# A change to a kernel

A Trainium2 kernel in Tile for eight cores. Each change is traced through the code before it is run; then its result is given, and at the end why.

## The inputs

From the reference program:

~~~python
kernel_name = 'mk_conv_attn_hybrid_d2_conv_nchw2048_r4_cdaf0f'
~~~

The reference program's inputs, by name, type and shape, before any split over the cores:

~~~text
x: bfloat16 [8, 512, 16, 16]
L0_conv_cfc_w: bfloat16 [512, 3]
L0_conv_bn_w: bfloat16 [512]
L0_conv_bn_b: bfloat16 [512]
L1_attn_w_q: bfloat16 [512, 512]
L1_attn_w_k: bfloat16 [512, 512]
L1_attn_w_v: bfloat16 [512, 512]
L1_attn_w_o: bfloat16 [512, 512]
L1_ffn_gate_w: bfloat16 [8, 512]
L1_ffn_wg: bfloat16 [8, 512, 256]
L1_ffn_wu: bfloat16 [8, 512, 256]
L1_ffn_wd: bfloat16 [8, 256, 512]
L1_ffn_sg: bfloat16 [512, 512]
L1_ffn_su: bfloat16 [512, 512]
L1_ffn_sd: bfloat16 [512, 512]
~~~

## The kernel

This version passes the check below.

~~~python
import numpy as np
import concourse.bass as bass
from concourse import mybir
from concourse.replica_groups import PhysicalAddress, get_dma_mask_from_physical, logical_to_physical_core_id
F32 = mybir.dt.float32
BF16 = mybir.dt.bfloat16
F16 = mybir.dt.float16
F32R = mybir.dt.float32r
ALU = mybir.AluOpType
ACT = mybir.ActivationFunctionType
AX = mybir.AxisListType
NT = 32
GRID = np.round(0.5 * np.sinh(np.linspace(-1, 1, NT + 1) * np.arcsinh(130.0)) * 64) / 64
SC = float(1.0 / np.sqrt(32.0) / 30.0)
BIG = 1e12
ORDER = """
    mask.0.1 mask.0.3 mask.0.0 mask.0.2 avp woe avb t1.0.2 avh M.0 t1.0.3 M.1 t1.1.0 msb.1 t1.0.0 t1.0.1 cb.0.0
    q.0.0 sq.0.0 cb.0.1 sq.0.1 vm.0 t1.1.1 t1.1.2 k.0.0 ve.0 rc.0 t1.1.3 c1.1 q.0.1 sq.1.0 rw.0 rr.0 eq.0 k.0.1
    ek.0 msb.0 v.0.0 v.0.1 sq.1.1 vm.1 ve.1 rc.1 s.0.0.0 m.0.0.1 ev.0 t.0.0.0 n.0.0.1 rw.1 rr.1 xn.1.0 t.0.0.1
    x.0.1 bc.0.1 n.0.0.0 m.0.0.3 x.0.3 bc.0.3 n.0.0.3 xn.1.1 m.0.0.0 x.0.0 q.1.0 n.0.0.2 q.1.1 bcc.0.3 bcc.0.1
    sub.0.1 e.0.1 bc.0.0 sel.0.1 m.0.0.2 x.0.2 bc.0.2 k.1.0 sub.0.3 eq.1 e.0.3 sel.0.3 bcc.0.0 sub.0.0 e.0.0
    bcc.0.2 sel.0.0 sub.0.2 e.0.2 s.1.0.0 m.1.0.1 t.1.0.1 n.1.0.2 k.1.1 m.1.0.3 pv.0.0 ek.1 sel.0.2 nr.0.0
    n.1.0.3 pv.0.1 nr.0.1 t.1.1.1 n.1.1.2 tra.0 aT.0 m.1.0.0 s.1.1.0 t.1.1.0 m.1.0.2 n.1.1.3 n.1.1.0 n.1.1.1
    m.1.1.2 m.1.1.3 y.1.1 x.1.1 wo.0 c1.0 c2.0.0 sq2.0.0 c2.0.1 sq2.0.1 v.1.0 m.1.1.0 v.1.1 ev.1 bc.1.2 v2.0
    ve2.0 rc2.0 m.1.1.1 y.1.0 t.1.0.0 wr.0 c2b.0 rw2.0 tl.0.1 tl.0.0 bcc.1.2 sub.1.2 bc.1.3 bcc.1.3 sub.1.3
    x.1.0 c2l.0 n.1.0.1 bc.1.1 n.1.0.0 bc.1.0 bcc.1.0 sub.1.0 e.1.2 sel.1.2 mr.0 bcc.1.1 e.1.0 sub.1.1 x2.0
    up.0.0 th.0.0 e.1.1 lg.0 ra.0 ex.0 up.0.4 u.0.4 th.0.4 up.0.3 up.0.6 u.0.6 th.0.6 a.0.0 h.0.0 rb.0 a.0.6
    b.0.6 a.0.4 b.0.4 e.1.3 sel.1.0 sel.1.1 up.0.5 u.0.5 pv.1.0 nr.1.0 sel.1.3 ct.0 cc.0 up.0.9 pv.1.1 nr.1.1
    th.0.5 a.0.5 b.0.5 u.0.3 th.0.9 th.0.3 a.0.3 u.0.9 a.0.9 b.0.9 b.0.3 cd.0 cw.0 h.0.6 up.0.7 u.0.7 th.0.7
    a.0.7 tra.1 aT.1 up.0.1 th.0.1 a.0.1 wo.1 c2.1.1 sq2.1.1 Y0 up.0.8 u.0.8 c2.1.0 sq2.1.0 b.0.7 dn.0.0 h.0.4
    v2.1 ve2.1 rc2.1 up.0.2 u.0.2 dn.0.6 rw2.1 h.0.5 h.0.1 c2b.1 c2l.1 dn.0.5 lg.1 th.0.8 a.0.8 dn.0.4 b.0.8
    th.0.2 a.0.2 tl.1.0 tl.1.1 uu.1.8 ug.1.8 ra.1 ex.1 b.0.2 h.0.3 h.0.7 th.1.8 rb.1 h.0.8 a.1.8 u.1.8 b.1.8
    h.0.2 wr.1 mr.1 ug.1.3 h.0.9 th.1.3 ct.1 ug.1.6 th.1.6 ug.1.9 th.1.9 uu.1.9 cc.1 u.1.9 dn.0.8 a.1.9 b.1.9
    uu.1.3 u.1.3 dn.0.7 uu.1.7 u.1.7 ug.1.7 a.1.3 cd.1 b.1.3 dn.0.9 th.1.7 a.1.7 cw.1 h.1.3 h.1.8 h.1.9 a.1.6
    dn.0.1 uu.1.2 ug.1.2 b.1.7 dn.0.3 dn.0.2 mine0 send0 th.1.2 a.1.2 h.1.7 u.1.2 b.1.2 ug.1.4 th.1.4 uu.1.6
    ug.1.5 u.1.6 b.1.6 h.1.6 th.1.5 a.1.5 uu.1.4 u.1.4 Y1.0 a.1.4 b.1.4 ug.1.0 uu.1.5 ug.1.1 uu.1.0 dn.1.0.6
    Y1.1 th.1.0 uu.1.1 h.1.4 dn.1.0.4 a.1.0 th.1.1 u.1.5 b.1.5 h.1.5 dn.1.0.5 dn.1.0.7 h.1.2 a.1.1 h.1.0
    dn.1.0.9 dn.1.0.3 dn.1.0.8 Y1.2 h.1.1 dn.1.0.0 dn.1.0.2 x2.1 dn.1.0.1 fin.0 dn.1.1.7 dn.1.1.8 dn.1.1.3 Y1.3
    dn.1.1.9 dn.1.1.5 dn.1.1.6 dn.1.1.2 dn.1.1.0 dn.1.1.1 dn.1.1.4 dn.1.2.4 dn.1.2.0 dn.1.2.2 dn.1.2.7 dn.1.2.6
    dn.1.2.3 fin.1 dn.1.2.9 dn.1.2.5 dn.1.2.8 dn.1.2.1 dn.1.3.7 fin.2 dn.1.3.0 dn.1.3.2 dn.1.3.1 dn.1.3.4
    dn.1.3.5 dn.1.3.8 dn.1.3.6 dn.1.3.9 dn.1.3.3 fin.3
"""
MODE = {
    "t1.0.2": 2, "t1.0.3": 2, "t1.1.0": 2, "sq.0.1": 1, "t1.1.2": 2, "t1.1.3": 1, "c1.1": 1, "bcc.1.2": 1,
    "sub.1.2": 1, "bcc.1.0": 1, "sub.1.0": 1, "bcc.1.1": 1, "sub.1.1": 1, "b.0.3": 1, "b.0.8": 1, "sq2.1.0": 1,
    "c2l.1": 1, "h.0.3": 1, "h.0.7": 1, "b.1.8": 1, "h.0.2": 1, "cc.1": 1, "b.1.9": 1, "b.1.3": 1, "b.1.7": 1,
    "h.1.3": 1, "h.1.8": 1, "b.1.2": 1, "h.1.6": 1, "h.1.2": 1, "x2.1": 1
}
TAG = {
    "pto": 1, "pM0": 1, "pq0": 1, "pk0": 1, "pv0": 1, "pvm0": 2, "prw0": 2, "pts000": 1, "pts001": 2, "pts002":
    1, "pts003": 2, "pbc03": 1, "pO01": 2, "ptr0": 2, "pW0": 1, "pwr0": 2, "pv20": 2, "plg0": 1, "pct0": 1,
    "pY": 2, "pu00": 1, "pu01": 1, "pu09": 2, "pM1": 2, "pvm1": 2, "prw1": 1, "pk1": 1, "pv1": 1, "pst100": 1,
    "pst102": 1, "pts100": 1, "pts102": 2, "pts110": 1, "pts111": 2, "pts113": 1, "pbc11": 1, "pbc12": 1,
    "pO10": 1, "pO11": 1, "ptr1": 1, "pwr1": 1, "pv21": 1, "prx1": 1, "plg1": 1, "pct1": 1, "pug0": 2, "puu0":
    1, "puu1": 1, "puu3": 1, "puu4": 1, "pug5": 1, "puu5": 1, "puu6": 1, "pug7": 1, "puu7": 1, "puu8": 1,
    "puu9": 1, "pY12": 2, "pY13": 1
}
def input_shard_spec():
    return {"x": (("core_a", "core_b", "hbm"), None, None, None)}
def _const_table():
    w = np.diff(GRID)
    first = lambda a: np.concatenate([a[:1], np.diff(a), [0.0]])
    dT = np.concatenate([GRID[:1], np.diff(GRID)])
    dT[-1] = 0.0
    j = np.arange(NT + 1)
    one = np.ones(NT + 1)
    rows = [GRID, dT, first(NT / w), first(w / NT), j, j / NT, j / NT**2, one, one / NT, one / NT**2]
    rows = np.repeat(np.concatenate(rows + [[-0.5]]).reshape(1, -1), 128, 0)
    return rows.astype(np.float32)
def kernel(tc, ins, outs):
    nc = tc.nc
    out = outs[0]
    tab = _const_table()
    NC_ = tab.shape[1]
    V, G, A, PE = nc.vector, nc.gpsimd, nc.scalar, nc.tensor
    with (
        tc.sbuf_pool(name="sb", bufs=1) as sb,
        tc.sbuf_pool(name="moe", bufs=4) as mp,
        tc.psum_pool(name="ps", bufs=1) as ps,
        tc.tile_pool(name="dr", bufs=1, space=bass.MemoryType.DRAM) as dr,
        tc.manual_schedule(
            engines={
                mybir.EngineType.PE,
                mybir.EngineType.Activation,
                mybir.EngineType.DVE,
                mybir.EngineType.Pool,
                mybir.EngineType.SP,
            }
        ),
    ):
        _cnt = [0]
        def T(shape, dt, name):
            return sb.tile(shape, dt, name=name)
        def PP(tag="a", bufs=4, dt=F32):
            _cnt[0] += 1
            n = 512 if dt == F32 else 1024
            return ps.tile([128, n], dt, name=f"p{tag}{_cnt[0]}", tag=tag, bufs=bufs)
        def GU(dt=F32):
            return PP("gu", 3, dt)
        xt = T([128, 4, 256], BF16, "xt")
        xv = ins["x"].rearrange("b (p k) h w -> p (b k) (h w)", k=4)
        nc.sync.dma_start(out=xt[:, 0:2, :], in_=xv[:, 0:2, :])
        nc.scalar.dma_start(out=xt[:, 2:4, :], in_=xv[:, 2:4, :])
        ct = T([128, NC_], F32, "ct")
        nc.sync.dma_start(out=ct[:], in_=nc.inline_tensor(tab, name="ctab")[:, :])
        wnat = {}
        wna = [sb.tile([128, 2, 2048], BF16, name=f"wna{i}", tag=f"wn{i}") for i in range(2)]
        for n in ("q", "k", "v"):
            wnat[n] = wna["qkv".index(n) // 2][:, "qkv".index(n) % 2, :].rearrange("p (g i) -> p g i", g=4)
            nc.sync.dma_start(out=wnat[n], in_=ins["L1_attn_w_" + n].rearrange("(g p) i -> p g i", p=128))
        cw3 = T([128, 4, 3], BF16, "cw3")
        nc.sync.dma_start(out=cw3[:], in_=ins["L0_conv_cfc_w"].rearrange("(p k) j -> p k j", k=4))
        bnw = T([128, 4], BF16, "bnw")
        bnb = T([128, 4], BF16, "bnb")
        nc.sync.dma_start(out=bnw[:], in_=ins["L0_conv_bn_w"].rearrange("(p k) -> p k", k=4))
        nc.sync.dma_start(out=bnb[:], in_=ins["L0_conv_bn_b"].rearrange("(p k) -> p k", k=4))
        wnat["o"] = wna[1][:, 1, :].rearrange("p (g i) -> p g i", g=4)
        nc.sync.dma_start(out=wnat["o"], in_=ins["L1_attn_w_o"].rearrange("(p k) i -> p k i", k=4))
        gwn = T([8, 512], BF16, "gwn")
        nc.sync.dma_start(out=gwn[:], in_=ins["L1_ffn_gate_w"][:, :])
        sgu = {}
        for n in ("sg", "su"):
            sgu[n] = T([128, 4, 512], BF16, n)
            nc.sync.dma_start(out=sgu[n][:], in_=ins["L1_ffn_" + n].rearrange("(p k) i -> p k i", k=4))
        sd = T([128, 4, 512], BF16, "sd")
        nc.sync.dma_start(out=sd[:], in_=ins["L1_ffn_sd"].rearrange("(t p) h -> p t h", p=128))
        wg, wu, wd = [], [], []
        for e in range(8):
            wg.append(T([128, 4, 256], BF16, f"wg{e}"))
            wu.append(T([128, 4, 256], BF16, f"wu{e}"))
            wd.append(T([128, 2, 512], BF16, f"wd{e}"))
            nc.sync.dma_start(out=wg[e][:], in_=ins["L1_ffn_wg"][e].rearrange("(p k) i -> p k i", k=4))
            nc.sync.dma_start(out=wu[e][:], in_=ins["L1_ffn_wu"][e].rearrange("(p k) i -> p k i", k=4))
            nc.sync.dma_start(out=wd[e][:], in_=ins["L1_ffn_wd"][e].rearrange("(t p) h -> p t h", p=128))
        pid = nc.sync.partition_id()
        thr0, dT, dI, dW, j0, j1, j2, o0, o1, o2 = [ct[:, i * (NT + 1) : (i + 1) * (NT + 1)] for i in range(10)]
        mhalf = ct[:, 10 * (NT + 1) : 10 * (NT + 1) + 1]
        warm = T([128, 1], F32, "warm")
        G.memset(warm[:], 0.0)
        A.activation(warm[:], warm[:], ACT.Sqrt)
        onesb = T([128, 128], BF16, "onesb")
        G.memset(onesb[:], 1.0)
        identf = T([128, 128], F32, "identf")
        G.memset(identf[:], 1.0)
        G.affine_select(identf[:], identf[:], [[-1, 128]], ALU.is_equal, 0.0, base=0, channel_multiplier=1)
        ident = identf[:]
        bdt = T([128, 32, 4], F32, "bdt")
        G.memset(bdt[:], 1.0 / 4096.0)
        G.affine_select(bdt[:], bdt[:], [[-4, 32], [0, 4]], ALU.is_ge, 0.0, base=0, channel_multiplier=1)
        G.affine_select(bdt[:], bdt[:], [[4, 32], [0, 4]], ALU.is_ge, 0.0, base=3, channel_multiplier=-1)
        bd = bdt[:].rearrange("p a b -> p (a b)")
        identb = T([128, 128], BF16, "identb")
        G.tensor_copy(identb[:], ident)
        onesm = T([128, 128], BF16, "onesm")
        G.memset(onesm[:], 1.0 / 512.0)
        maskb = T([128, 128], BF16, "maskb")
        G.memset(maskb[:], 0.0)
        G.affine_select(maskb[:], maskb[:], [[-1, 128]], ALU.is_ge, -1e30, base=0, channel_multiplier=1)
        vaug = [T([128, 16, 33], BF16, f"va{i}") for i in range(2)]
        for i in range(2):
            G.memset(vaug[i][:, :, 32:33], 1.0)
        def dummy(n):
            d = PP("y", 1)
            for _ in range(n):
                PE.matmul(d[:, 0:128], lhsT=onesb[:], rhs=onesb[:], start=True, stop=True, skip_group_check=True)
        st = T([128, 2, 4], F32, "st")
        U01 = T([128, 2, 4], F32, "U01")
        U = T([128, 3, 4], F32, "U")
        junk = T([128, 256], BF16, "junk")
        junkv = T([128, 256], BF16, "junkv")
        for k in range(3):
            A.activation(junk[:], xt[:, k, :], ACT.Square, accum_out=st[:, 1, k : k + 1])
        for h in range(2):
            V.tensor_reduce(
                out=st[:, 0, 2 * h : 2 * h + 2], in_=xt[:, 2 * h : 2 * h + 2, :], axis=AX.X, op=ALU.add
            )
        V.scalar_tensor_tensor(
            junkv[:], xt[:, 3, :], 1.0, xt[:, 3, :], ALU.mult, ALU.mult, accum_out=st[:, 1, 3:4]
        )
        V.tensor_reduce(out=U01[:, 1, 0:2], in_=xt[:, 0:2, :], axis=AX.X, op=ALU.max)
        gst = PP()
        PE.matmul(gst[:, 0:8], lhsT=bd, rhs=st[:].rearrange("p a k -> p (a k)"), start=True, stop=True)
        pw = T([128, 5], F32, "pw")
        cv = T([128, 4], F32, "cv")
        V.scalar_tensor_tensor(cv[:], st[:, 0, :], -1.0 / 256.0, st[:, 0, :], ALU.mult, ALU.mult)
        gs = T([128, 2], F32, "gs")
        V.tensor_reduce(out=gs[:], in_=gst[:, 0:8].rearrange("p (a k) -> p a k", a=2), axis=AX.X, op=ALU.add)
        gm = gs[:, 0:1]
        ngm = T([128, 1], F32, "ngm")
        V.tensor_reduce(out=ngm[:], in_=gst[:, 0:4], axis=AX.X, op=ALU.add, negate=True)
        V.tensor_tensor(cv[:], st[:, 1, :], cv[:], ALU.add)
        gv = T([128, 1], F32, "gv")
        V.scalar_tensor_tensor(gv[:], ngm[:], gm, gs[:, 1:2], ALU.mult, ALU.add)
        V.tensor_scalar(pw[:, 0:4], cv[:], 1.0 / 255.0, 0.0, ALU.mult, ALU.max)
        V.tensor_scalar(pw[:, 4:5], gv[:], 0.0, 1e-5, ALU.max, ALU.add)
        pr = T([128, 5], F32, "pr")
        A.activation(pr[:], pw[:], ACT.Sqrt)
        A.activation(warm[:], warm[:], ACT.Tanh)
        V.tensor_scalar(U01[:, 0, :], st[:, 0, :], 1.0 / 256.0, None, ALU.mult)
        V.tensor_reduce(out=U01[:, 1, 2:4], in_=xt[:, 2:4, :], axis=AX.X, op=ALU.max)
        rst = T([128, 1], F32, "rst")
        V.reciprocal(rst[:], pr[:, 4:5])
        cstd = pr[:, 0:4]
        rstd = rst[:]
        V.tensor_scalar(U[:, 0:2, :], U01[:], gm, rstd, ALU.subtract, ALU.mult)
        V.tensor_scalar(U[:, 2, :], cstd, rstd, None, ALU.mult)
        hr = T([128, 6], F32, "hr")
        G.tensor_scalar(hr[:, 0:1], rstd, 0.5, 0.0, ALU.mult, ALU.add)
        G.tensor_scalar(hr[:, 1:2], rstd, 0.5, 1.0, ALU.mult, ALU.add)
        G.tensor_tensor(hr[:, 2:3], hr[:, 0:1], ngm[:], ALU.mult)
        G.tensor_scalar(hr[:, 3:6], hr[:, 0:3], 1.0 / 512.0, 0.0, ALU.mult, ALU.add)
        cwb3 = T([128, 3, 4], F32, "cwb3")
        bns = T([128, 4], F32, "bns")
        G.tensor_scalar(bns[:], bnw[:], float(1.0 / np.sqrt(1.0 + 1e-5)), 0.0, ALU.mult, ALU.add)
        G.tensor_tensor(
            cwb3[:], cw3[:].rearrange("p k j -> p j k"), bns[:].unsqueeze(1).to_broadcast([128, 3, 4]), ALU.mult
        )
        gz = T([128, 4, 4, 4], F32, "gz")
        G.memset(gz[:], 0.0)
        G.tensor_copy(gz[:, 3, 3, :], bnb[:])
        mT4 = T([128, 4, 128], BF16, "mT4")
        G.memset(mT4[:], 0.0)
        for jj in range(4):
            sl = mT4[32 * jj : 32 * jj + 32, :, :]
            G.affine_select(sl, sl, [[-32, 4], [1, 128]], ALU.is_ge, -1e30, base=0, channel_multiplier=-1)
        cwn = T([128, 3, 3, 4], F32, "cwn")
        for n, f in enumerate((-1.0, 3.0, -3.0)):
            G.tensor_scalar(cwn[:, n, :, :], cwb3[:], f, 0.0, ALU.mult, ALU.add)
        wT = {n: T([128, 4, 512], BF16, "wT" + n) for n in "qkv"}
        woT = T([128, 4, 512], BF16, "woT")
        wos = T([128, 4], F32, "wos")
        womb = T([128, 4], BF16, "womb")
        gateT = T([128, 4, 8], BF16, "gateT")
        def tr_qkv(n, kk):
            pt = GU(BF16)
            for k2 in range(2):
                for g in range(4):
                    PE.transpose(
                        pt[:, k2 * 512 + g * 128 : k2 * 512 + (g + 1) * 128],
                        wnat[n][:, g, kk * 2 + k2 :: 4],
                        identb[:],
                    )
            A.copy(wT[n][:, 2 * kk : 2 * kk + 2, :], pt[:])
        woe = []
        def tr_o(gg):
            pt = GU(BF16)
            for g2 in range(2):
                g = gg * 2 + g2
                for k in range(4):
                    PE.transpose(
                        pt[:, g2 * 512 + k * 128 : g2 * 512 + (k + 1) * 128],
                        wnat["o"][:, k, g * 128 : (g + 1) * 128],
                        identb[:],
                    )
            if gg == 1:
                woe.append(pt)
                return
            for g2 in range(2):
                g = gg * 2 + g2
                A.activation(
                    woT[:, g, :], pt[:, g2 * 512 : (g2 + 1) * 512], ACT.Identity, bias=wos[:, g : g + 1]
                )
        def tr_gate():
            pt = GU(BF16)
            for k in range(4):
                PE.transpose(pt[:, k * 8 : (k + 1) * 8], gwn[:, k::4], identb[0:8, 0:8])
            A.copy(gateT[:], pt[:, 0:32])
        def wo_mean():
            wp = PP()
            for g in range(4):
                for k in range(4):
                    PE.matmul(
                        wp[:, g : g + 1],
                        lhsT=wnat["o"][:, k, g * 128 : (g + 1) * 128],
                        rhs=onesm[:, 0:1],
                        start=k == 0,
                        stop=k == 3,
                    )
            A.activation(wos[:], wp[:, 0:4], ACT.Copy, scale=-1.0)
            A.copy(womb[:], wp[:, 0:4])
        tr_qkv("q", 0)
        tr_qkv("q", 1)
        fill = [
            [lambda: tr_qkv("k", 0), lambda: tr_qkv("k", 1)],
            [lambda: tr_qkv("v", 0)],
            [wo_mean, lambda: tr_qkv("v", 1)],
            [lambda: tr_o(0)],
        ]
        nd = [1, 6, 6, 2]
        Uf = U[:].rearrange("p j k -> p (j k)")
        def compare(r, v, sub, thr):
            n = thr.shape[-1]
            cmpt = T([128, 12, n], BF16, f"cmpt{r}")
            cnt = PP()
            for lo, hi in ((0, 8), (8, 12)):
                a = v[:, lo:hi].unsqueeze(2).to_broadcast([128, hi - lo, n])
                b = thr.unsqueeze(1).to_broadcast([128, hi - lo, n])
                if sub is None:
                    V.tensor_tensor(cmpt[:, lo:hi, :], a, b, ALU.is_le)
                else:
                    V.scalar_tensor_tensor(cmpt[:, lo:hi, :], a, sub, b, ALU.subtract, ALU.is_le)
                for c in range(lo, hi):
                    PE.matmul(cnt[:, 0:n], lhsT=onesb[:], rhs=cmpt[:, c, :], start=c == 0, stop=c == 11)
            for f in fill[r]:
                f()
            dummy(nd[r])
            return cnt
        def below(cnt, table, name):
            n = table.shape[-1]
            o = T([128, 1], F32, name)
            jk = T([128, NT + 1], F32, name + "j")
            V.scalar_tensor_tensor(jk[:, 0:n], cnt[:, 0:n], 767.5, table, ALU.is_lt, ALU.mult, accum_out=o[:])
            return o
        cnt = compare(0, Uf, None, thr0)
        lw = below(cnt, dW, "lw")
        lt = below(cnt, dT, "lt")
        thr1 = T([128, NT], F32, "thr1")
        V.tensor_scalar(thr1[:], j0[:, 1:], lw[:], None, ALU.mult)
        li = below(cnt, dI, "li")
        cnt = compare(1, Uf, lt[:], thr1[:])
        w3 = T([128, 1], F32, "w3")
        G.tensor_tensor(w3[:], lw[:], lw[:], ALU.mult)
        G.tensor_tensor(w3[:], w3[:], lw[:], ALU.mult)
        cws = T([128, 3, 12], F32, "cws")
        G.tensor_scalar(cws[:], cwn[:].rearrange("p n j k -> p n (j k)"), w3[:], 0.0, ALU.mult, ALU.add)
        G.tensor_copy(gz[:, 0, 0:3, :], cws[:, 0, :].rearrange("p (j k) -> p j k", k=4))
        cw3s = T([128, 12], F32, "cw3s")
        G.tensor_scalar(cw3s[:], cws[:, 0, :], -1.0, 0.0, ALU.mult, ALU.add)
        v1 = T([128, 12], F32, "v1")
        V.tensor_scalar(v1[:], Uf, lt[:], li[:], ALU.subtract, ALU.mult)
        m1 = below(cnt, o0[:, 1:], "m1")
        cnt = compare(2, v1[:], m1[:], j1[:, 1:])
        v2 = T([128, 12], F32, "v2")
        V.tensor_scalar(v2[:], v1[:], m1[:], None, ALU.subtract)
        m2 = below(cnt, o1[:, 1:], "m2")
        cnt = compare(3, v2[:], m2[:], j2)
        vt = T([128, 12], F32, "vt")
        V.tensor_scalar(vt[:], v2[:], m2[:], None, ALU.subtract)
        v = vt[:]
        vsq = T([128, 12], F32, "vsq")
        V.tensor_tensor(vsq[:], v, v, ALU.mult)
        m3 = below(cnt, o2, "m3")
        ab = T([128, 2, 12], F32, "ab")
        V.tensor_scalar(ab[:, 0, :], v, m3[:], -BIG, ALU.is_gt, ALU.mult)
        V.tensor_scalar(ab[:, 1, :], v, m3[:], -BIG, ALU.is_le, ALU.mult)
        V.tensor_tensor(ab[:, 0, :], ab[:, 0, :], v, ALU.add)
        V.tensor_tensor(ab[:, 1, :], ab[:, 1, :], v, ALU.subtract)
        abm = T([128, 2], F32, "abm")
        V.tensor_reduce(out=abm[:], in_=ab[:], axis=AX.X, op=ALU.max)
        abp = PP()
        for i in range(2):
            PE.matmul(
                abp[:, i * 128 : (i + 1) * 128],
                lhsT=abm[:, i : i + 1].to_broadcast([128, 128]),
                rhs=ident,
                start=True,
                stop=True,
            )
        tr_gate()
        tr_o(1)
        sel = T([128, 1], F32, "sel")
        mk = T([128, NT + 1], F32, "mk")
        V.tensor_scalar(mk[:], cnt[:, 0 : NT + 1], 768.0, 0.0, ALU.is_equal, ALU.add, accum_out=sel[:])
        gj = lambda n: gz[:, n, 0:3, :].rearrange("p j k -> p (j k)")
        V.tensor_tensor(gj(1), cws[:, 1, :], v, ALU.mult)
        V.tensor_scalar(sel[:], sel[:], 1.0, -0.5, ALU.min, ALU.mult)
        V.tensor_tensor(gj(2), cws[:, 2, :], vsq[:], ALU.mult)
        V.tensor_tensor(vsq[:], vsq[:], v, ALU.mult)
        V.tensor_tensor(gj(3), cw3s[:], vsq[:], ALU.mult)
        AB = T([128, 2], F32, "AB")
        V.tensor_reduce(out=AB[:], in_=abp[:, 0:256].rearrange("p (a t) -> p a t", a=2), axis=AX.X, op=ALU.max)
        S = T([128, 4, 4], F32, "S")
        V.tensor_reduce(out=S[:], in_=gz[:].rearrange("p n j k -> p n k j"), axis=AX.X, op=ALU.add)
        dab = T([128, 1], F32, "dab")
        V.tensor_scalar(dab[:], AB[:, 0:1], AB[:, 1:2], sel[:], ALU.add, ALU.mult)
        med = T([128, 1], F32, "med")
        V.tensor_tensor(med[:], AB[:, 0:1], dab[:], ALU.add)
        z = T([128, 3, 4], F32, "z")
        V.scalar_tensor_tensor(z[:, 0, :], S[:, 0, :], med[:], S[:, 1, :], ALU.mult, ALU.add)
        V.scalar_tensor_tensor(z[:, 1, :], z[:, 0, :], med[:], S[:, 2, :], ALU.mult, ALU.add)
        V.scalar_tensor_tensor(z[:, 2, :], z[:, 1, :], med[:], S[:, 3, :], ALU.mult, ALU.add)
        th = T([128, 4], F32, "th")
        A.activation(th[:], z[:, 2, :], ACT.Tanh, scale=0.5)
        avb = T([128, 2, 4], F32, "avb")
        avh = T([128, 2, 4], BF16, "avh")
        avs = T([128, 1], BF16, "avs")
        two = range(2)
        t1f = [T([128, 4, 128], F32, f"t1f{i}") for i in two]
        c1f = [T([128, 4, 128], F32, f"c1f{i}") for i in two]
        msb = [T([128, 128], F32, f"msb{i}") for i in two]
        cb1 = [[T([128, 2, 128], BF16, f"c1b{i}{h}") for h in two] for i in two]
        sq1 = [T([128, 4, 128], BF16, f"sq1{i}") for i in two]
        sq2 = sq1
        c2b = T([128, 4, 128], BF16, "c2b")
        c2l = T([128, 4, 128], BF16, "c2l")
        qT = [T([128, 4, 128], BF16, f"qT{i}") for i in two]
        kT = [T([128, 4, 128], BF16, f"kT{i}") for i in two]
        rr = [T([128, 128], F32, f"rr{i}") for i in two]
        mx = [T([128, i + 1, 16], F32, f"mx{i}") for i in two]
        tt = [sb.tile([128, i + 1, 16, 128], F16, name=f"tt{i}") for i in two]
        tm = [T([128, 16], BF16, f"tm{i}") for i in two]
        P = [T([128, i + 1, 16, 128], BF16, f"P{i}") for i in two]
        an = [T([128, 4, 4, 32], BF16, f"an{i}") for i in two]
        aT = [T([128, 4, 128], BF16, f"aT{i}") for i in two]
        rs = [T([128, 16], F32, f"rs{i}") for i in two]
        c2f = [T([128, 4, 128], F32, f"c2f{i}") for i in two]
        tl = [T([128, 4, 128], BF16, f"tl{i}") for i in two]
        cw = [T([128, 128], BF16, f"cw{i}") for i in two]
        for i in two:
            G.memset(cw[i][:], 0.0)
        cwT = [T([8, 128], BF16, f"cwT{i}") for i in two]
        cwd = [dr.tile([8, 128], BF16, name=f"cwd{i}") for i in two]
        cwb = [T([128, 8, 128], BF16, f"cwb{i}") for i in two]
        x2 = [T([128, 4, 128], F32, f"x2{i}") for i in two]
        mr = [T([128, 128], F32, f"mr{i}") for i in two]
        mine0 = T([128, 4, 128], BF16, "mine0")
        mine1 = [T([128, 128], BF16, f"mine1{k}") for k in range(4)]
        every0t = sb.tile([128, 4, 8, 128], BF16, name="every0", tag="wn0")
        every0 = [every0t[:, k, :, :] for k in range(4)]
        every1t = sb.tile([128, 4, 8, 128], BF16, name="every1", tag="wn1")
        every1 = [every1t[:, k, :, :] for k in range(4)]
        smalls = {}
        def S1(name, n=1):
            smalls[name] = T([128, n], F32, name.replace(".", "_"))
            return smalls[name]
        ov = out.rearrange("r (p k) h w -> p r k (h w)", k=4)
        GW = [
            (
                lambda k, it, s=s: sgu["sg"][:, k, (2 * s + it) * 128 : (2 * s + it + 1) * 128],
                lambda k, it, s=s: sgu["su"][:, k, (2 * s + it) * 128 : (2 * s + it + 1) * 128],
                lambda it, k, s=s: sd[:, 2 * s + it, k::4],
            )
            for s in two
        ] + [
            (
                lambda k, it, e=e: wg[e][:, k, it * 128 : (it + 1) * 128],
                lambda k, it, e=e: wu[e][:, k, it * 128 : (it + 1) * 128],
                lambda it, k, e=e: wd[e][:, it, k::4],
            )
            for e in range(8)
        ]
        pt = {}
        bufs_of = [("a", 4), ("gu", 3), ("y", 1)]
        def Q(name, dt=F32):
            pt[name] = PP(*bufs_of[TAG.get(name, 0)], dt=dt)
            return pt[name]
        def g4(t):
            return t[:].rearrange("p (g t) -> p g t", g=4)
        def row4(ap, n=4):
            return ap.unsqueeze(1).to_broadcast([128, n, 128])
        def mm(o, l, r, a, z):
            PE.matmul(o, lhsT=l, rhs=r, start=a, stop=z, skip_group_check=True)
        eng = lambda name, table: table[MODE.get(name, 0)]
        def op_avh():
            V.tensor_scalar(avh[:, 0, :], th[:], hr[:, 3:4], hr[:, 4:5], ALU.mult, ALU.add)
            V.scalar_tensor_tensor(
                avh[:, 1, :], th[:], 1.0, hr[:, 5:6].to_broadcast([128, 4]), ALU.add, ALU.mult, accum_out=avs[:]
            )
        def op_avb():
            V.tensor_scalar(avb[:, 1, :], th[:], 1.0, hr[:, 2:3], ALU.add, ALU.mult)
        def op_avp():
            G.tensor_scalar(avb[:, 0, :], th[:], hr[:, 0:1], hr[:, 1:2], ALU.mult, ALU.add)
        def op_woe():
            for g in (2, 3):
                A.activation(
                    woT[:, g, :], woe[0][:, (g - 2) * 512 : (g - 1) * 512], ACT.Identity, bias=wos[:, g : g + 1]
                )
        def op_t1(i, k):
            sl = slice(i * 128, (i + 1) * 128)
            a_, b_ = avb[:, 0, k : k + 1], avb[:, 1, k : k + 1]
            if MODE.get(f"t1.{i}.{k}", 0) != 1:
                eng(f"t1.{i}.{k}", (V, A, G)).tensor_scalar(t1f[i][:, k, :], xt[:, k, sl], a_, b_, ALU.mult, ALU.add)
            else:
                A.activation(t1f[i][:, k, :], xt[:, k, sl], ACT.Identity, scale=a_, bias=b_)
        def op_M(i):
            M = Q(f"pM{i}")
            for k in range(4):
                mm(
                    M[:, 0:128],
                    avh[:, 0, k : k + 1].to_broadcast([128, 128]),
                    xt[:, k, i * 128 : (i + 1) * 128],
                    k == 0,
                    False,
                )
            mm(M[:, 0:128], avs[:].to_broadcast([128, 128]), onesb[:], False, True)
        def op_msb(i):
            if MODE.get(f"msb.{i}", 0) == 0:
                A.copy(msb[i][:], pt[f"pM{i}"][:, 0:128])
            else:
                V.tensor_copy(msb[i][:], pt[f"pM{i}"][:, 0:128])
        def op_cb(i, h):
            V.tensor_tensor(
                cb1[i][h][:], t1f[i][:, 2 * h : 2 * h + 2, :], row4(pt[f"pM{i}"][:, 0:128], 2), ALU.subtract
            )
        def op_sq(i, h):
            o = sq1[i][:, 2 * h : 2 * h + 2, :]
            a = cb1[0][h][:] if i == 0 else c1f[1][:, 2 * h : 2 * h + 2, :]
            if MODE.get(f"sq.{i}.{h}", 0) == 0:
                A.activation(o, a, ACT.Square)
            else:
                V.tensor_tensor(o, a, a, ALU.mult)
        def op_xn(i, h):
            eng(f"xn.{i}.{h}", (G, V)).tensor_tensor(
                cb1[i][h][:], c1f[i][:, 2 * h : 2 * h + 2, :], row4(rr[i][:], 2), ALU.mult
            )
        def proj(i, n, h):
            pp = Q(f"p{n}{i}") if h == 0 else pt[f"p{n}{i}"]
            c = lambda k: cb1[i][k // 2][:, k % 2, :]
            for k in (2 * h, 2 * h + 1):
                if n == "v":
                    mm(pp[:], c(k), wT["v"][:, k, :], k == 0, k == 3)
                    continue
                for g in range(4):
                    mm(
                        pp[:, g * 128 : (g + 1) * 128],
                        wT[n][:, k, g * 128 : (g + 1) * 128],
                        c(k),
                        k == 0 and g == 0,
                        k == 3,
                    )
        op_q = lambda i, h: proj(i, "q", h)
        op_k = lambda i, h: proj(i, "k", h)
        op_v = lambda i, h: proj(i, "v", h)
        def varsum(name, sq):
            vp = Q(name)
            for k in range(4):
                mm(vp[:, 0:1], sq[:, k, :], onesm[:, 0:1], k == 0, k == 3)
        op_vm = lambda i: varsum(f"pvm{i}", sq1[i])
        op_v2 = lambda i: varsum(f"pv2{i}", sq2[i])
        def addeps(name, p):
            V.tensor_scalar(S1(name)[:], p[:, 0:1], 1e-5, None, ALU.add)
        op_ve = lambda i: addeps(f"ve{i}", pt[f"pvm{i}"])
        op_ve2 = lambda i: addeps(f"vf{i}", pt[f"pv2{i}"])
        def rpow(o, a):
            G.tensor_tensor(S1(o)[:], smalls[a][:], mhalf, ALU.pow)
        op_rc = lambda i: rpow(f"rc{i}", f"ve{i}")
        op_rc2 = lambda i: rpow(f"rd{i}", f"vf{i}")
        def torow(name, c):
            mm(Q(name)[:, 0:128], smalls[c][:].bitcast(F32R).to_broadcast([128, 128]), ident.bitcast(F32R), True, True)
        op_rw = lambda i: torow(f"prw{i}", f"rc{i}")
        op_rw2 = lambda i: torow(f"prx{i}", f"rd{i}")
        def op_rr(i):
            if MODE.get(f"rr.{i}", 0) == 0:
                A.copy(rr[i][:], pt[f"prw{i}"][:, 0:128])
            else:
                V.tensor_copy(rr[i][:], pt[f"prw{i}"][:, 0:128])
        def copy_on(name, o, a):
            if MODE.get(name, 0) == 0:
                A.copy(o, a)
            else:
                V.tensor_copy(o, a)
        def evac_qk(n, o, i):
            if i == 0:
                V.tensor_tensor(o, g4(pt[f"p{n}{i}"]), row4(rr[i][:]), ALU.mult)
            else:
                copy_on(f"e{n}.{i}", o, g4(pt[f"p{n}{i}"]))
        def op_eq(i):
            evac_qk("q", qT[i][:], i)
        def op_ek(i):
            evac_qk("k", kT[i][:], i)
        def op_ev(i):
            o, a = vaug[i][:, :, 0:32], pt[f"pv{i}"][:].rearrange("p (h d) -> p h d", h=16)
            if i == 0:
                A.activation(o, a, ACT.Copy, scale=smalls[f"rc{i}"][:])
            else:
                copy_on(f"ev.{i}", o, a)
        def op_c1(i):
            eng(f"c1.{i}", (G, V)).tensor_tensor(c1f[i][:], t1f[i][:], row4(msb[i][:]), ALU.subtract)
        def op_mask(i, jj):
            mm(Q(f"pst{i}{i}{jj}")[:], identb[:], maskb[:].unsqueeze(1).to_broadcast([128, 4, 128]), True, False)
        def op_s(i, j, p):
            jjs = range(4)
            if i == 1:
                for jj in jjs:
                    Q(f"pst{i}{j}{jj}")
            if i == j == 1:
                for b in range(4):
                    for jj in jjs:
                        r = slice(32 * jj, 32 * jj + 32)
                        mm(
                            g4(pt[f"pst{i}{j}{jj}"])[:, :, 32 * b : 32 * b + 32],
                            mT4[r, b, :],
                            identb[r, r].unsqueeze(1).to_broadcast([32, 4, 32]),
                            b == 0,
                            False,
                        )
            for g in range(4):
                for jj in jjs:
                    r = slice(32 * jj, 32 * jj + 32)
                    mm(pt[f"pst{i}{j}{jj}"][:, g * 128 : (g + 1) * 128], qT[i][r, g, :], kT[j][r, g, :], j != i, True)
        def op_m(i, j, jj):
            V.tensor_reduce(
                out=mx[i][:, j, 4 * jj : 4 * jj + 4], in_=g4(pt[f"pst{i}{j}{jj}"]), axis=AX.X, op=ALU.max
            )
        def op_t(i, j, p):
            jjs = (2 * p, 2 * p + 1)
            for jj in jjs:
                Q(f"pts{i}{j}{jj}")
            for g in range(4):
                for jj in jjs:
                    r = slice(32 * jj, 32 * jj + 32)
                    mm(pt[f"pts{i}{j}{jj}"][:, g * 128 : (g + 1) * 128], kT[j][r, g, :], qT[i][r, g, :], True, True)
        def op_n(i, j, jj):
            A.activation(tt[i][:, j, 4 * jj : 4 * jj + 4, :], g4(pt[f"pts{i}{j}{jj}"]), ACT.Tanh, scale=SC)
        def op_y(i, p):
            sl = slice(8 * p, 8 * p + 8)
            V.tensor_tensor(mx[1][:, 0, sl], mx[1][:, 0, sl], mx[1][:, 1, sl], ALU.max)
        def op_x(i, p):
            sl = slice(4 * p, 4 * p + 4) if i == 0 else slice(8 * p, 8 * p + 8)
            A.activation(tm[i][:, sl], mx[i][:, 0, sl], ACT.Tanh, scale=SC)
        def op_bc(i, jj):
            bc = Q(f"pbc{i}{jj}")
            for g in range(4):
                mm(
                    bc[:, g * 128 : (g + 1) * 128],
                    tm[i][:, 4 * jj + g : 4 * jj + g + 1].to_broadcast([128, 128]),
                    identb[:],
                    True,
                    True,
                )
        def op_sub(i, jj):
            sl = tt[i][:, :, 4 * jj : 4 * jj + 4, :]
            b = g4(pt[f"pbc{i}{jj}"]).unsqueeze(1).to_broadcast([128, i + 1, 4, 128])
            if MODE.get(f"bcc.{i}.{jj}", 0) == 1:
                b = g4(bcs[i, jj][:]).unsqueeze(1).to_broadcast([128, i + 1, 4, 128])
            V.tensor_tensor(sl, sl, b, ALU.subtract)
        bcs = {}
        def op_bcc(i, jj):
            if MODE.get(f"bcc.{i}.{jj}", 0) == 1:
                bcs[i, jj] = mp.tile([128, 512], BF16, name="bcs", bufs=4)
                A.copy(bcs[i, jj][:], pt[f"pbc{i}{jj}"][:])
        def op_e(i, jj):
            sl = slice(4 * jj, 4 * jj + 4)
            A.activation(P[i][:, :, sl, :], tt[i][:, :, sl, :], ACT.Exp, scale=30.0)
        def op_sel(i, jj):
            dl = P[i][:, i, 4 * jj : 4 * jj + 4, :]
            G.affine_select(dl, dl, [[0, 4], [1, 128]], ALU.is_ge, 0.0, base=0, channel_multiplier=-1)
        def op_pv(i, b):
            O3 = Q(f"pO{i}{b}")[:, 0:264].rearrange("p (h d) -> p h d", h=8)
            for h8 in range(8):
                hp = b * 8 + h8
                for j in range(i + 1):
                    PE.matmul(
                        O3[:, h8, :],
                        lhsT=P[i][:, j, hp, :],
                        rhs=vaug[j][:, 4 * (hp % 4) + hp // 4, :],
                        start=j == 0,
                        stop=j == i,
                    )
        def op_nr(i, b):
            O = pt[f"pO{i}{b}"][:, 0:264]
            r = rs[i][:, 8 * b : 8 * b + 8]
            V.reciprocal(r, O.rearrange("p (h d) -> p h d", h=8)[:, :, 32])
            V.tensor_tensor(
                an[i][:].rearrange("p g jj d -> p jj g d")[:, 2 * b : 2 * b + 2, :, :],
                O.rearrange("p (jj g d) -> p jj g d", jj=2, g=4)[:, :, :, 0:32],
                r.rearrange("p (jj g) -> p jj g", jj=2).unsqueeze(3).to_broadcast([128, 2, 4, 32]),
                ALU.mult,
            )
        def op_tra(i):
            t = Q(f"ptr{i}", BF16)
            for g in range(4):
                PE.transpose(t[:, g * 128 : (g + 1) * 128], an[i][:, g, :, :].rearrange("p jj d -> p (jj d)"), identb[:])
        def op_aT(i):
            A.copy(aT[i][:], pt[f"ptr{i}"][:, 0:512])
        def op_wo(i):
            W = Q(f"pW{i}")
            for k in range(4):
                for g in range(4):
                    mm(
                        W[:, k * 128 : (k + 1) * 128],
                        woT[:, g, k * 128 : (k + 1) * 128],
                        aT[i][:, g, :],
                        g == 0,
                        g == 3,
                    )
        def op_wr(i):
            w = Q(f"pwr{i}")
            for g in range(4):
                mm(w[:, 0:128], womb[:, g : g + 1].to_broadcast([128, 128]), aT[i][:, g, :], g == 0, g == 3)
        def op_mr(i):
            V.tensor_tensor(mr[i][:], pt[f"pwr{i}"][:, 0:128], msb[i][:], ALU.add)
        def op_c2(i, h):
            sl = slice(2 * h, 2 * h + 2)
            V.tensor_tensor(
                c2f[i][:, sl, :],
                pt[f"pW{i}"][:, h * 256 : (h + 1) * 256].rearrange("p (k t) -> p k t", k=2),
                c1f[i][:, sl, :],
                ALU.add,
            )
        def op_sq2(i, h):
            sl = slice(2 * h, 2 * h + 2)
            if MODE.get(f"sq2.{i}.{h}", 0) == 0:
                A.activation(sq2[i][:, sl, :], c2f[i][:, sl, :], ACT.Square)
            else:
                V.tensor_tensor(sq2[i][:, sl, :], c2f[i][:, sl, :], c2f[i][:, sl, :], ALU.mult)
        def op_tl(i, h):
            sl = slice(2 * h, 2 * h + 2)
            V.tensor_tensor(tl[i][:, sl, :], c2f[i][:, sl, :], row4(pt[f"prx{i}"][:, 0:128], 2), ALU.mult)
        def op_x2(i):
            eng(f"x2.{i}", (G, V)).tensor_tensor(x2[i][:], c2f[i][:], row4(mr[i][:]), ALU.add)
        def op_c2b(i):
            A.copy(c2b[:], c2f[i][:])
        def op_c2l(i):
            eng(f"c2l.{i}", (G, V)).tensor_tensor(c2l[:], c2f[i][:], c2b[:], ALU.subtract)
        def op_lg(i):
            p = Q(f"plg{i}")
            for n, t in enumerate((c2b, c2l)):
                for k in range(4):
                    mm(p[:, 0:8], t[:, k, :], gateT[:, k, :], n + k == 0, n + k == 4)
        def op_ra(i):
            l = S1(f"lg{i}", 8)
            V.tensor_scalar(l[:], pt[f"plg{i}"][:, 0:8], smalls[f"rd{i}"][:], None, ALU.mult)
            V.max(out=S1(f"m8{i}", 8)[:], in_=l[:])
            V.tensor_scalar(S1(f"nm{i}")[:], smalls[f"m8{i}"][:, 0:1], -1.0, None, ALU.mult)
        def op_ex(i):
            A.activation(S1(f"ex{i}", 8)[:], smalls[f"lg{i}"][:], ACT.Exp, bias=smalls[f"nm{i}"][:])
        def op_rb(i):
            em, es, er = S1(f"em{i}", 8), S1(f"es{i}"), S1(f"er{i}")
            V.scalar_tensor_tensor(
                em[:],
                smalls[f"lg{i}"][:],
                smalls[f"m8{i}"][:, 1:2],
                smalls[f"ex{i}"][:],
                ALU.is_ge,
                ALU.mult,
                accum_out=es[:],
            )
            V.reciprocal(er[:], es[:])
            V.tensor_scalar(cw[i][:, 0:8], em[:], er[:], 0.5, ALU.mult, ALU.mult)
        def op_ct(i):
            PE.transpose(Q(f"pct{i}", BF16)[:, 0:128], cw[i][:], identb[:])
        def op_cc(i):
            copy_on(f"cc.{i}", cwT[i][:], pt[f"pct{i}"][0:8, 0:128])
        def op_cd(i):
            nc.sync.dma_start(out=cwd[i][:], in_=cwT[i][:])
            nc.sync.dma_start(
                out=cwb[i][:].rearrange("p e t -> p (e t)"),
                in_=cwd[i][:].rearrange("e t -> (e t)").unsqueeze(0).to_broadcast([128, 1024]),
            )
        hs, th_, a_, u_, b_ = {}, {}, {}, {}, {}
        def up_half(o, i, e, half):
            for it in two:
                for k in range(4):
                    mm(o[:, it * 128 : (it + 1) * 128], GW[e][half](k, it), tl[i][:, k, :], k == 0, k == 3)
        gp, upp = {}, {}
        def op_up(i, e):
            gu = Q(f"pu{i}{e}")
            gp[i, e], upp[i, e] = gu[:, 0:256], gu[:, 256:512]
            up_half(gp[i, e], i, e, 0)
            up_half(upp[i, e], i, e, 1)
        def op_ug(i, e):
            gp[i, e] = Q(f"pug{e}")[:, 0:256]
            up_half(gp[i, e], i, e, 0)
        def op_uu(i, e):
            upp[i, e] = Q(f"puu{e}")[:, 0:256]
            up_half(upp[i, e], i, e, 1)
        def op_th(i, e):
            th_[i, e] = mp.tile([128, 256], BF16, name="th_", bufs=3)
            A.activation(th_[i, e][:], gp[i, e], ACT.Tanh, scale=0.5)
        def op_a(i, e):
            a_[i, e] = mp.tile([128, 256], BF16, name="a_", bufs=3)
            V.scalar_tensor_tensor(a_[i, e][:], th_[i, e][:], 1.0, gp[i, e], ALU.add, ALU.mult)
        def op_u(i, e):
            if MODE.get(f"b.{i}.{e}", 0) == 1:
                u_[i, e] = mp.tile([128, 256], BF16, name="u_", bufs=2)
                A.copy(u_[i, e][:], upp[i, e])
        def op_b(i, e):
            b_[i, e] = mp.tile([128, 256], BF16, name="b_", bufs=6)
            if MODE.get(f"b.{i}.{e}", 0) == 1:
                G.tensor_tensor(b_[i, e][:], a_[i, e][:], u_[i, e][:], ALU.mult)
            else:
                V.tensor_tensor(b_[i, e][:], a_[i, e][:], upp[i, e], ALU.mult)
        def op_h(i, e):
            h = mp.tile([128, 2, 128], BF16, name="h_", bufs=14)
            hs[i, e] = h
            if e < 2:
                V.scalar_tensor_tensor(
                    h[:].rearrange("p a t -> p (a t)"), a_[i, e][:], 0.5, upp[i, e], ALU.mult, ALU.mult
                )
            else:
                eng(f"h.{i}.{e}", (G, V)).tensor_tensor(
                    h[:],
                    b_[i, e][:].rearrange("p (a t) -> p a t", a=2),
                    row4(cwb[i][:, e - 2, :], 2),
                    ALU.mult,
                )
        started = {}
        def down(Y, key, c, k, e, h, first, last):
            for it in two:
                mm(Y[:, c : c + 128], GW[e][2](it, k), h[:, it, :], first and it == 0, last and it == 1)
        def op_cw(i):
            pass
        def op_Y0():
            Q("pY")
        def op_Y1(k):
            Q(f"pY1{k}")
        def op_dn(i, *ke):
            if i == 0:
                (e,) = ke
                n = started["Y"] = started.get("Y", 0) + 1
                for it in two:
                    for k in range(4):
                        mm(
                            pt["pY"][:, k * 128 : (k + 1) * 128],
                            GW[e][2](it, k),
                            hs[0, e][:, it, :],
                            n == 1 and it == 0 and k == 0,
                            n == 10 and it == 1,
                        )
            else:
                k, e = ke
                n = started[k] = started.get(k, 0) + 1
                for it in two:
                    mm(
                        pt[f"pY1{k}"][:, 0:128],
                        GW[e][2](it, k),
                        hs[1, e][:, it, :],
                        n == 1 and it == 0,
                        n == 10 and it == 1,
                    )
        def op_mine0():
            V.tensor_tensor(mine0[:], g4(pt["pY"]), x2[0][:], ALU.add)
        def op_fin(k):
            V.tensor_tensor(mine1[k][:], pt[f"pY1{k}"][:, 0:128], x2[1][:, k, :], ALU.add)
        def to_rank0(pieces):
            for arm in tc.SwitchCoreId([mybir.EngineType.Pool], n=256):
                rank = arm.logical % 8
                phys = [
                    logical_to_physical_core_id(arm.logical - rank + q, arm.node_id_4) for q in range(8)
                ]
                dst = PhysicalAddress.from_phys(phys[0], node_id=arm.node_id_4)
                masks = [get_dma_mask_from_physical(p, phys[0]) for p in phys]
                if rank == 0:
                    cc.wait_entry_barrier(synchronizes=[land for _, land, _ in pieces])
                    for sem, land, src in pieces:
                        cc.wait_inc(sem, sum(m.bit_count() for m in masks[1:]), acquire=[land])
                    continue
                for sem, land, src in pieces:
                    cc.remote_dma(
                        land[:, rank, :],
                        src,
                        remote_sem=sem,
                        pid=dst.pnc,
                        routing_id=dst.rid,
                        dma_engine_mask=masks[rank],
                    )
        def op_send0():
            to_rank0([(cc.sems[4 + k], every0[k], mine0[:, k, :]) for k in range(4)])
            with tc.If(pid == 0):
                nc.sync.dma_start(out=ov[:, 0, :, 0:128], in_=mine0[:])
                for k in range(4):
                    nc.sync.dma_start(out=ov[:, 1:8, k, 0:128], in_=every0[k][:, 1:8, :])
        def op_dm(n):
            dummy(n)
        ops = {n[3:]: f for n, f in locals().items() if n.startswith("op_")}
        with tc.collective(
            replica_groups=[list(range(8))], shared_outs=[every0t[:], every1t[:]], sems=8
        ) as cc:
            for item in ORDER.split():
                name, *args = item.split(".")
                ops[name](*map(int, args))
            to_rank0([(cc.sems[k], every1[k], mine1[k][:]) for k in range(4)])
        own = lambda k: nc.sync.dma_start(out=ov[:, 0, k, 128:256], in_=mine1[k][:])
        got = lambda k: nc.sync.dma_start(out=ov[:, 1:8, k, 128:256], in_=every1[k][:, 1:8, :])
        with tc.If(pid == 0):
            for f, k in ((own, 0), (got, 0), (own, 1), (got, 1), (own, 2), (got, 2), (own, 3), (got, 3)):
                f(k)
~~~

## The check

Each version is built for the chip and then run in the instruction-level simulator with its race detector on. The run must end, and the outputs must be finite and agree with the reference within bounds. A version can fail by a data race, a semaphore race, a deadlock, NaN or inf, wrong values, a read of memory that it has not written, or a refusal by the build. The simulator fills memory that was never written with NaN and refuses most reads of bytes that still belong to an earlier tile. Tile gives a tile its slot at its first write; tiles of one tag take their slots in the order in which the code first writes them, while other ready work may be reordered; a deadlock over slots is found when the kernel is built.

## Change 1, to the kernel above

~~~diff
--- before.py
+++ after.py
@@ -218,11 +218,10 @@
         gz = T([128, 4, 4, 4], F32, "gz")
         G.memset(gz[:], 0.0)
         G.tensor_copy(gz[:, 3, 3, :], bnb[:])
+        maskT = T([128, 128], BF16, "maskT")
+        G.memset(maskT[:], 0.0)
+        G.affine_select(maskT[:], maskT[:], [[1, 128]], ALU.is_ge, -1e30, base=0, channel_multiplier=-1)
         mT4 = T([128, 4, 128], BF16, "mT4")
-        G.memset(mT4[:], 0.0)
-        for jj in range(4):
-            sl = mT4[32 * jj : 32 * jj + 32, :, :]
-            G.affine_select(sl, sl, [[-32, 4], [1, 128]], ALU.is_ge, -1e30, base=0, channel_multiplier=-1)
         cwn = T([128, 3, 3, 4], F32, "cwn")
         for n, f in enumerate((-1.0, 3.0, -3.0)):
             G.tensor_scalar(cwn[:, n, :, :], cwb3[:], f, 0.0, ALU.mult, ALU.add)
@@ -358,6 +357,16 @@
             )
         tr_gate()
         tr_o(1)
+        mtp = PP("y", 1)
+        for b in range(4):
+            PE.matmul(
+                mtp[:, b * 128 : (b + 1) * 128],
+                lhsT=identb[:, 32 * b : 32 * b + 32].unsqueeze(1).to_broadcast([128, 4, 32]),
+                rhs=maskT[:],
+                start=True,
+                stop=True,
+            )
+        A.copy(mT4[:], mtp[:].rearrange("p (b s) -> p b s", b=4))
         sel = T([128, 1], F32, "sel")
         mk = T([128, NT + 1], F32, "mk")
         V.tensor_scalar(mk[:], cnt[:, 0 : NT + 1], 768.0, 0.0, ALU.is_equal, ALU.add, accum_out=sel[:])
~~~

### Trace

1. The hunks, in order.
 - Setup: Pool's memset of `mT4` and its four per-quadrant `affine_select` calls go. `maskT` ([128,128] BF16, 256 bytes per partition) arrives, with one memset and one `affine_select` on Pool. The `mT4` allocation stays.
 - After `tr_o(1)`: `mtp = PP("y", 1)`, one F32 PSUM bank under tag `y`; four matmuls into columns b*128 to (b+1)*128; then `A.copy` of the bank into `mT4`.

2. What the old code put into `mT4`. For `sl = mT4[32 * jj : 32 * jj + 32, :, :]` the pattern `[[-32, 4], [1, 128]]` with multiplier -1 keeps 0 where s - 32b - c >= 0, c being the partition inside the slice, and fills -1e30 elsewhere. So mT4[32jj+c, b, s] is 0 exactly when s >= 32b + c, identically for each jj.

3. What `maskT` holds. `G.affine_select(maskT[:], maskT[:], [[1, 128]], ... channel_multiplier=-1)` keeps 0 where s - p >= 0. Row 0 is all zero. Row 40 is -1e30 for s = 0..39 and 0 from 40. Row 127 is 0 only at s = 127. The memset before it writes every byte, so the in-place read meets no unwritten memory.

4. Is the replication matmul the right way round? TensorE computes lhsT.T @ rhs. Column m = 32a + c of the stationary operand is identb[:, 32b + c], since `unsqueeze(1).to_broadcast([128, 4, 32])` repeats the 32 columns over a. Therefore out[32a+c, s] = maskT[32b+c, s].
 - b=0: partition 0 takes row 0, partition 33 takes row 1, partition 127 takes row 31.
 - b=1: partition 40 (a=1, c=8) takes row 40, which is 0 from s = 40. The old entry at jj=1, c=8, b=1 demands s >= 32+8 = 40. Equal.
 - b=3: partition 127 takes row 96+31 = 127; the old entry demands s >= 127. Equal.
 All 128 partitions and all four blocks agree with step 2.

5. Can the product make a NaN, or a rounded mask? Each sum has one term 1 * value and 127 terms 0 * value. 0 * -1e30 is a signed zero, not NaN, because -1e30 is finite in BF16. The fp32 sum is exactly the BF16 value, and the copy back to BF16 is exact. `op_s` then multiplies the same numbers as before by `identb[r, r]`.

6. Do four `start=True` matmuls in one bank disturb each other? The Trainium skill's page on PSUM says a starting matmul clears the `has_written` bits of the whole bank on the quadrants it writes, but not the data. Each matmul here is a complete group, overwrites its own 128 columns, and is followed by none that accumulates there. Earlier blocks keep their data. 4*128 = 512 fp32 is exactly one bank, and each output is 128 columns, inside the 512 limit.

7. Are the operands legal? Both inputs are BF16 in SBUF on 128 partitions, with dim 0 untouched by the broadcast. The stationary operand has free shape 4 x 32 with step 0 on the outer dimension, 128 columns in all. Step-0 stationary operands occur in `avs[:].to_broadcast([128, 128])`, and three-dimensional moving ones in `op_mask`, but a stationary operand of two free dimensions is new. The skill describes an operand as step/count pairs up to 4-D, so the encoding has room for it. Whether the builder adds a rank test is not printed; no printed line refuses it. The copy reads F32 from PSUM on ScalarE and writes BF16 into SBUF, where the narrow-write rule for PSUM does not apply. The source view "p (b s) -> p b s" and `mT4[:]` are both [128,4,128].

8. Does the single `y` slot deadlock? Before `mtp`, tag `y` is used by `dummy(nd[r])`, for r = 0..3: tiles written by PE and read by nobody, so each is free when its last matmul finishes. `mtp` is then first written by PE after `abp`, `tr_gate` and `tr_o(1)`. The next `y` tile is `pvm0` at `vm.0`, far into ORDER (`pM0` and `pq0` are `gu`; the `pst00*` tiles default to `a`). Its first write must wait for `A.copy(mT4...)`.
 - On ScalarE that copy stands behind the copy of `tr_gate`, and before `th`.
 - It needs only the four matmuls, whose inputs come from Pool's setup code.
 - Nothing on ScalarE ahead of it needs `pvm0` or any op from ORDER.
 So PE waits on ScalarE, and ScalarE waits on earlier PE work: no cycle. The tag allocation stays 4 + 3 + 1 = 8 banks.

9. Can the copy read while PE writes the bank? The copy reads all of `mtp`, so Tile gives it a dependency on all four matmuls. `pvm0` takes the slot only after the release, which depends on the copy. That excludes a PE write against a ScalarE read in one bank. Other tiles lie in other banks, so concurrent `a` and `gu` traffic does not meet it.

10. Who writes `mT4` before its readers? The only reader is `op_s(1, 1, 0)` through `mT4[r, b, :]`, at `s.1.1.0`. The copy covers all 128 partitions, all four b and all 128 s, and stands before the ORDER loop. The tile has the same name, so the dependency ScalarE to PE is tracked. `s.0.0.0` uses `maskb` and `s.1.0.0` uses no mask; neither reads it.

11. Pool side: were the removed calls ordering anything? They touched only `mT4`, and no explicit wait or increment stands with them. `identb` is written by `G.tensor_copy(identb[:], ident)` earlier on Pool and is a tracked producer for PE. The neighbours `gz` and `cwn` share no bytes with `maskT`. On ScalarE, the copy before `th` needs no new function, since copy is in every table set by the skill's account.

12. Space: 256 bytes per partition more in SBUF, small; the PSUM pool does not grow.

13. Weighing. The mask is reproduced value for value, the bank has one writer at a time, and the `y` chain is acyclic. The riskiest new access is the reuse of the `y` bank by `pvm0` after `mtp`; `A.copy(mT4[:], ...)`, standing before every ORDER op on ScalarE, closes it. What remains is the unseen treatment of a stationary operand with two free dimensions, a modest chance of refusal. The forecast is a pass.

Verdict before the run: it passes the check (chance of passing: 88 in 100).

### Result

The version was refused by the build.

~~~text
AssertionError: matmul: the stationary operand (lhsT) lowers to [[128, 128], [0, 4], [1, 32]], which must be a [K, M] pattern with exactly one free dimension (got 3 dims including the partition dim); slice or rearrange lhsT so its free dims merge (the compiler back end: "RHS AP can only have one free dimension")
~~~

## Trying a fix

Step 7 left this open and found no refusal in print. The message gives it: `identb[:, 32 * b : 32 * b + 32].unsqueeze(1).to_broadcast([128, 4, 32])` lowers to [128, 128], [0, 4], [1, 32], two free dimensions that cannot merge, where `lhsT` may have one. The repeated columns must lie contiguous in SBUF.

~~~diff
--- before.py
+++ after.py
@@ -219,4 +219,9 @@
         G.memset(gz[:], 0.0)
         G.tensor_copy(gz[:, 3, 3, :], bnb[:])
+        identr = T([128, 4, 128], BF16, "identr")
+        G.tensor_copy(
+            identr[:].rearrange("p b (a c) -> p b a c", a=4),
+            identb[:].rearrange("p (b c) -> p b c", b=4).unsqueeze(2).to_broadcast([128, 4, 4, 32]),
+        )
         maskT = T([128, 128], BF16, "maskT")
         G.memset(maskT[:], 0.0)
@@ -362,5 +367,5 @@
             PE.matmul(
                 mtp[:, b * 128 : (b + 1) * 128],
-                lhsT=identb[:, 32 * b : 32 * b + 32].unsqueeze(1).to_broadcast([128, 4, 32]),
+                lhsT=identr[:, b, :],
                 rhs=maskT[:],
                 start=True,
~~~

`identr[:, b, :]` is one contiguous run of 128 columns, and column 32a+c still equals `identb[:, 32b+c]`, so the product stays the mask of step 4. Pool writes the tile in full before PE reads it. It adds 1024 bytes per partition, on a total estimated at about 190 of 208 KiB. The copy's source has three free dimensions, as the output of `op_nr` does. A small risk remains of another refusal, or of a fault the first one hid. Chance of passing: 92 in 100.

The patched version was refused by the build.

~~~text
[INTERNAL_ERROR] [NCC_INLA001] Unhandled exception with message: === BIR verification failed ===
Reason: Instruction output is consumed by FP32r matmult I-677 but is not rounded to FP32r
Instruction: I-189
Opcode: TensorScalarAffineSelect
Instruction Source: (TensorScalarAffineSelect: I-189)Source Kernel "test_kernel:timed_kernel"File "kernel.py",line 145
~~~

### A second try, on top of the first

The refusal over two free dimensions is gone; a second fault now shows. Line 145, counted in the kernel, is the `G.affine_select` on `identf`, named as I-189. Its output is plain F32. The only FP32r matmuls are those of `torow`, which reads it through `ident.bitcast(F32R)`, so I-677 is likely the one of `rw.0`. A bitcast rounds nothing. `smalls[c][:].bitcast(F32R)` is the same slip, since `rpow` writes F32 on Pool. The kernel before the change had both lines and passed; likely the changed Pool setup made the verifier see the producer, but no printed line shows how. Rounded producers would repair it, and so would a matmul that reads F32. Dropping both bitcasts mends both operands in one line and follows the `abp` matmul, which already takes `ident` and a broadcast F32 column.

~~~diff
--- before.py
+++ after.py
@@ -551,5 +551,5 @@
         op_rc2 = lambda i: rpow(f"rd{i}", f"vf{i}")
         def torow(name, c):
-            mm(Q(name)[:, 0:128], smalls[c][:].bitcast(F32R).to_broadcast([128, 128]), ident.bitcast(F32R), True, True)
+            mm(Q(name)[:, 0:128], smalls[c][:].to_broadcast([128, 128]), ident, True, True)
         op_rw = lambda i: torow(f"prw{i}", f"rc{i}")
         op_rw2 = lambda i: torow(f"prx{i}", f"rd{i}")
~~~

No FP32r matmul remains, so no producer has to be rounded to it. The `torow` product has one nonzero term per column and keeps its F32 value, at least as exact as before, and the shape and dtypes equal those of `abp`, accepted in the passing kernel. Bank, slot order and dependencies stay. The risk left is a further fault hidden behind the build, in the mask copy or the new tile. Chance of passing: 88 in 100.

The patched version passed the check.

The run confirms the two patches together; neither was tested alone against a pass, and the patched version was not run on a chip. They cure the refusals and keep the mask change; the second gives up the FP32r reading in `torow`. Why the verifier accepted both bitcasts before the change stays a guess. "The repeated columns must lie contiguous in SBUF" is too strong: one free dimension is enough, as in the strided `sd[:, 2 * s + it, k::4]`.

## Why change 1 failed

The builder wants a matmul's lhsT as a [K, M] pattern with one free dimension; the rule comes from the message. The two free dimensions here, [0, 4] and [1, 32], could merge only when the outer step equals inner step times inner count. Before the change, Pool wrote `mT4` directly and no stationary operand had this form.

The second refusal has a rule of its own, again from a message: in this build the output of the `affine_select` that the FP32r matmul reads has to be written rounded to FP32r, and `bitcast` rounds nothing. The kernel before the change had the same bitcasts and passed, so the rule was not enforced there. What brought it out is not shown by any run. With both operands of `torow` read as F32, no matmul falls under it.

On a chip. The build refuses this version, so no program exists and nothing reaches a chip.

The trace in hindsight. Step 7 went wrong. It saw that "a stationary operand of two free dimensions is new", then reasoned "The skill describes an operand as step/count pairs up to 4-D, so the encoding has room for it". It admitted that a rank test of the builder was not printed, yet let that general statement about operands weigh for a particular operand of matmul. The step even cited `avs[:].to_broadcast([128, 128])`, which is a single free dimension of step 0, beside moving operands with more dimensions.

The printed code hinted at the limit. The replicated stationary operands are single-dimension broadcasts such as `avh[:, 0, k : k + 1].to_broadcast([128, 128])`, strided ones are single slices such as `sd[:, 2 * s + it, k::4]`, and `op_tra` flattens its input with `rearrange("p jj d -> p (jj d)")`.

Step 13 named the refusal as what remains but called it "a modest chance" and ranked the `y` slot above it. Step 8 also named the wrong next tile of tag `y`, and steps 9 and 13 repeat it: `TAG` has "pM1": 2, so the next one is `pM1` at `M.1`, the twelfth entry of ORDER, before `pvm0` at `vm.0`, the twenty-second and so not far into ORDER. The conclusion stands, because `A.copy(mT4[:], ...)` comes before every ORDER op on ScalarE and frees the slot for `pM1` just the same.

The mask arithmetic of steps 2 to 5 agrees with the patched version, which keeps it and passes. The trace did not look at the FP32r operands of `torow`. The change leaves those lines alone and the kernel before it passed with them, so the code gave little reason to expect that refusal.

To carry over. When a change gives matmul a new lhsT, write out its step/count pairs and check that the free dimensions merge into one; a multi-dimensional moving operand elsewhere does not license the same on the stationary side.
